# A change to a kernel

A Trainium2 kernel in raw Bass for eight cores. Each change is traced through the code before it is run; then its result is given, and at the end why.

## The inputs

From the reference program:

~~~python
kernel_name = 'mk_adj_resnorm_d1_adj_r2_348090'
_drawn_inputs = setup_inputs
def setup_inputs(seed: int=0):
    np.random.seed(seed)
    _w = jnp.asarray
    def _rec_inputs():
        import jax
        import jax.numpy as jnp
        _gk = jax.random.key(seed)
        x = -9.806e-05 + 1 * jax.random.normal(jax.random.fold_in(_gk, 1), (8192, 128), jnp.float32)
        _w = (1.0 + jnp.arange(8192, dtype=jnp.float32)) ** (-0.5)
        _w = _w / _w.mean()
        _pij = jnp.clip(0.00195312 * _w[:, None] * _w[None, :], 0.0, 1.0)
        _a = jax.random.uniform(jax.random.fold_in(_gk, 2), (8192, 8192)) < _pij
        _a = jnp.logical_or(_a, jnp.eye(8192, dtype=bool))
        _af = _a.astype(jnp.float32)
        adj = _af
        return (x, adj)
    x, adj = _rec_inputs()
    def _L0_gnn_setup():
        import jax, jax.numpy as jnp
        import numpy as np
        N, F_IN, HEADS, F_OUT = (2048, 128, 4, 32)
        DENSITY = 0.05
        key = jax.random.key(seed)
        k_x, k_adj, k_w, k_as, k_ad, k_b = jax.random.split(key, 6)
        x = jax.random.normal(k_x, (N, F_IN), dtype=jnp.float32)
        adj = (jax.random.uniform(k_adj, (N, N)) < DENSITY).astype(jnp.float32)
        adj = jnp.maximum(adj, jnp.eye(N, dtype=jnp.float32))
        weight = jax.random.normal(k_w, (HEADS * F_OUT, F_IN), dtype=jnp.float32) * 0.1
        att_src = jax.random.normal(k_as, (1, HEADS, F_OUT), dtype=jnp.float32) * 0.1
        att_dst = jax.random.normal(k_ad, (1, HEADS, F_OUT), dtype=jnp.float32) * 0.1
        bias = jax.random.normal(k_b, (HEADS * F_OUT,), dtype=jnp.float32) * 0.1
        return {'x': x, 'adj_matrix': adj, 'weight': weight, 'att_src': att_src, 'att_dst': att_dst, 'bias': bias}
    _L0_gnn_all = _L0_gnn_setup()
    _L0_gnn_in = {k: v for k, v in _L0_gnn_all.items() if k in ('weight', 'att_src', 'att_dst', 'bias')}
    del _L0_gnn_all
    return {'x': x, 'adj': adj, 'L0_gnn_weight': _L0_gnn_in['weight'], 'L0_gnn_att_src': _L0_gnn_in['att_src'], 'L0_gnn_att_dst': _L0_gnn_in['att_dst'], 'L0_gnn_bias': _L0_gnn_in['bias']}
def setup_inputs(seed=0):
    import zlib
    import numpy as np
    out = dict(_drawn_inputs(seed))
    spreads = {}
    factors = {}
    for name, (base, spread) in spreads.items():
        noise = np.random.default_rng([zlib.crc32(name.encode()), seed]).standard_normal(out[name].shape)
        drawn = base * np.exp(spread * noise) if base else spread * noise
        out[name] = jnp.asarray(drawn.astype(out[name].dtype))
    for name, factor in factors.items():
        out[name] = (out[name] * factor).astype(out[name].dtype)
    return out
~~~

## The kernel

This version passes the check below.

~~~python
from contextlib import ExitStack
import numpy as np
import concourse.bass as bass
from concourse import mybir
ALU = mybir.AluOpType
ACT = mybir.ActivationFunctionType
AX = mybir.AxisListType
F32 = mybir.dt.float32
I32 = mybir.dt.int32
F16 = mybir.dt.float16
BF16 = mybir.dt.bfloat16
F8 = mybir.dt.float8e4
P = 128
NCORES = 8
STEEP = 2.0 ** 30
FEATURE_SCALE = 2.0 ** 15
LEAK = 0.2
EPS = 1e-5
RING = 8
ROUND = 1
CHUNK = 8
PIECE = 8
VALS = 3
EARLY_STEPS = 4
HIGH_LAG = 1
LOW_LAG = 2
PART = 2
LAST_BY_TILE = 4
CUT = 2.0 ** -6
GROUPS = ((0, 1), (1, 2), (2, 4), (4, 8))
PE_ORDER = "p0 s0 d0 z s1 d1 s2 s3 d2 s4 d3 s5 s6 s7 p1 t b p2 p3 p4 p5 p6 p7".split()
ACT_ORDER = "p0 d0 d1 d2 d3 c0 p1 c1 p2 e0 c2 p3 e1 p4 h0 p5 h1 p6 p7 c3 e2 h2 e3 q h3".split()
DVE_ORDER = ("l0 l1 l2 z l3 t0 l4 f0 l5 c0 c1 l6 l7 a f2 b c2 t1 g f3 f4 r1 k0 f5 k1 w0 f6 n0 m0 m1 t2 n1 c3 x0 k2 r2 w1 x1 n2 "
             "t3 f7 m2 k3 r3 m3 n3 w2 w3 x2 x3").split()
ROW_HEADS = (3, 2, 1, 0)
EARLY_ROUNDS = 4
AHEAD = 4
LEFT_OUT = 6
EARLY_LEFT = 4
BY_POOL = ()
ACT_HEADS = (2, 3, 2, 3, 2, 3, 2, 3)
FIRST_HEADS = (2, 3, 2, 2, 2, 2, 2, 2)
def gat_resnorm(nc, xT, x_own, adj, w_nat_in, w_t_in, att_src, att_dst, bias, out):
    K, N = xT.shape
    ND = x_own.shape[0]
    HEADS, FO = att_src.shape[1], att_src.shape[2]
    HF = HEADS * FO
    EXT = HF + 2 * HEADS
    NT, DT = N // P, ND // P
    NR, NCH, NPIECE = NT // ROUND, NT // CHUNK, 2 * NT // PIECE
    V = FO + 1
    HALF = 2 * V
    SPAN = 2 * HALF
    ROW = HEADS * V
    MERGED, LAST = HEADS - 1, HEADS - 1
    SHARED = MERGED * V
    FIRST_KIND = SHARED + HALF
    SECOND_KIND = FIRST_KIND + SHARED
    SUMS = SECOND_KIND + FIRST_KIND
    BANK = 512
    PER_BANK = BANK // EXT
    NH = ND // BANK
    NPART = DT // PART
    assert K == P and HF == P and ND == CHUNK * P and HEADS == 4 and SUMS <= BANK and DT == 8 and LEFT_OUT % PART == 0
    assert NCH == 8 and HEADS * NT <= 256 and EXT <= 136
    assert RING == NCH and NT % RING == 0 and ROUND == 1 and LAST_BY_TILE <= RING
    with ExitStack() as ctx:
        def sb(name, shape, dt=F32):
            return ctx.enter_context(nc.sbuf_tensor(name, shape, dt))
        def sem(name):
            return ctx.enter_context(nc.semaphore(name))
        ps = ctx.enter_context(nc.psum_tensor("ps", [P, DT, BANK], F32))
        feat = sb("feat", [P, NT, HEADS, SPAN], F16)
        x_cols = sb("x_cols", [P, NCH, ND])
        masks = sb("masks", [P, RING, HEADS, ND], F8)
        hs = sb("hs", [P, NT, EXT])
        d_rows = sb("d_rows", [P, HEADS, ND])
        val = sb("val", [P, VALS, PIECE * HF])
        s_all = sb("s_all", [P, NT, HEADS])
        wgt = sb("wgt", [P, 2, NT, HEADS])
        wgt_n = sb("wgt_n", [P, 2, NT, HEADS])
        w_s16 = sb("w_s16", [P, HEADS], BF16)
        w_abs = sb("w_abs", [P, HF + HEADS])
        x_max = sb("x_max", [P, NCH])
        size_w = sb("size_w", [P, HEADS])
        slack_w = sb("slack_w", [P, HEADS])
        ref_s = sb("ref_s", [P, HEADS])
        d_rel = sb("d_rel", [P, DT, HEADS])
        q_own = sb("q_own", [P, DT, HEADS + 1])
        part_max = sb("part_max", [P, HEADS + 1])
        row_max = sb("row_max", [HEADS + 1, 1])
        diag_max = sb("diag_max", [HEADS + 1, HEADS + 1])
        glob = sb("glob", [P, HEADS + 1])
        head_size = sb("head_size", [P, HEADS])
        inv_size = sb("inv_size", [P, HEADS])
        ident = sb("ident", [P, P])
        ones = sb("ones", [P, P])
        head_mask = sb("head_mask", [P, HEADS])
        w_nat = sb("w_nat", [P, K])
        att = sb("att", [P, 2])
        att_cols = sb("att_cols", [P, 8])
        w_ext = sb("w_ext", [P, EXT])
        w_rep = sb("w_rep", [P, HEADS, P])
        xb = sb("xb", [P, DT, HF])
        bias_rows = sb("bias_rows", [P, HF])
        inv_den = sb("inv_den", [P, DT, HEADS])
        stats = sb("stats", [P, DT, 6])
        mean_var = sb("mean_var", [P, DT, 2])
        var_eps = sb("var_eps", [P, DT])
        rstd = sb("rstd", [P, DT])
        minus_half = sb("minus_half", [P, DT])
        minus_mean = sb("minus_mean", [P, DT])
        shift = sb("shift", [P, DT])
        a_f8 = x_cols[:, :, :].bitcast(F8).rearrange("p c (j n) -> p (c j) n", n=ND)
        a_words = a_f8.bitcast(I32)
        m_words = masks[:, :, :, :].bitcast(I32)
        x16 = x_cols[:, :, :].bitcast(BF16).rearrange("p c (n k) -> p c n k", k=2)[:, :, :, 1]
        h_of = hs[:, :, 0:HF].rearrange("p t (h f) -> p t h f", h=HEADS)
        s_of = hs[:, :, HF:HF + HEADS]
        d_of = hs[:, 0:DT, HF + HEADS:EXT]
        wgt_s = w_rep[:, :, :].rearrange("p h (a b) -> p (h a b)", a=1).rearrange("p (k t h) -> p k t h", k=2, h=HEADS)
        hs_flat = hs[:, :, :].rearrange("p t k -> p (t k)")
        both_kinds = {True: ps[:, :, 0:2 * FIRST_KIND].rearrange("p t (q c) -> p t q c", q=2),
                      False: ps[:, :, 0:2 * ROW].rearrange("p t (q c) -> p t q c", q=2)}
        y = hs_flat[:, 0:DT * HF].rearrange("p (t k) -> p t k", t=DT)
        main_rows = hs_flat[:, DT * HF:DT * (HF + FIRST_KIND)].rearrange("p (t k) -> p t k", t=DT)
        main = main_rows.rearrange("p t (h v) -> p t h v", h=HEADS + 1)
        by_level = feat[:, :, :, :].rearrange("p t h (l k v) -> p t l k h v", l=2, k=2)
        by_kind = feat[:, :, :, :].rearrange("p t h (l k v) -> p l k t h v", l=2, k=2)
        rough = ps[:, 7, 0:HEADS * NT]
        att_psum = ps[:, 7, 0:2 * HEADS]
        w_sums = ps[:, 6, 0:HF + HEADS]
        max_rows = ps[0:HEADS + 1, 6, 0:P]
        max_all = ps[:, 6, P:P + HEADS + 1]
        w_in = sem("w_in")
        w_t_there = sem("w_t_there")
        first_half_in = sem("first_half_in")
        att_in = sem("att_in")
        x_in = [sem(f"x_in{c}") for c in range(NCH)]
        own_in = sem("own_in")
        consts = sem("consts")
        w_psum = sem("w_psum")
        w_ready = sem("w_ready")
        att_ready = sem("att_ready")
        rel_ready = sem("rel_ready")
        d_rel_ready = sem("d_rel_ready")
        q_ready = sem("q_ready")
        proj_psum = sem("proj_psum")
        hs_copied = sem("hs_copied")
        d_psum = sem("d_psum")
        d_copied = sem("d_copied")
        x_maxed = sem("x_maxed")
        rough_psum = sem("rough_psum")
        s_ready = sem("s_ready")
        prep = sem("prep")
        max_psum = sem("max_psum")
        exps = sem("exps")
        wgt_ready = sem("wgt_ready")
        val_ready = sem("val_ready")
        high_done = sem("high_done")
        rest_done = sem("rest_done")
        den_done = sem("den_done")
        den_step = sem("den_step")
        den_by_pool = sem("den_by_pool")
        adj_in = [sem(f"adj_in{r}") for r in range(RING // ROUND)]
        cmp_s = sem("cmp_s")
        cmp_v = sem("cmp_v")
        wanted_done = sem("wanted_done")
        masks_ready = sem("masks_ready")
        tile_used = sem("tile_used")
        sums_done = sem("sums_done")
        epi = sem("epi")
        xb_ready = sem("xb_ready")
        residual_done = sem("residual_done")
        stats_done = sem("stats_done")
        mv_ready = sem("mv_ready")
        rstd_step = sem("rstd_step")
        shift_ready = sem("shift_ready")
        norm_by_scalar = sem("norm_by_scalar")
        norm_by_vector = sem("norm_by_vector")
        stored = sem("stored")
        def group_of(jt):
            return next(g for g, (first, end) in enumerate(GROUPS) if first * CHUNK <= jt < end * CHUNK)
        def act_heads(i):
            return FIRST_HEADS[i] if i < len(FIRST_HEADS) else ACT_HEADS[i % len(ACT_HEADS)]
        def by_scalar(i):
            return sum(act_heads(j) > 0 for j in range(i + 1))
        def rows_needed(h):
            return (ROW_HEADS.index(h) + 1) * NH
        def part(k):
            return slice(k * PART, (k + 1) * PART)
        def piece(n):
            return slice(n // 2 * PIECE, (n // 2 + 1) * PIECE), n % 2, val[:, n % VALS, :].rearrange(
                "p (t h f) -> p t h f", t=PIECE, h=HEADS)
        def columns(tiles, level, kind):
            first = level * HALF + kind * V
            return feat[:, tiles, :, first:first + FO]
        def pieces_at(i):
            n = i // 4 + 2
            return (n,) if i >= 8 and i % 4 == 0 and n < NPIECE else ()
        block = ctx.enter_context(nc.Block())
        @block.sync
        def _(sp):
            sp.dma_start(w_nat[:, :], w_nat_in).then_inc(w_in, 16)
            half = CHUNK * P // 2
            sp.dma_start(x_cols[:, 0, 0:half], xT[:, 0:half]).then_inc(first_half_in, 16)
            sp.dma_start(x_cols[:, 0, half:2 * half], xT[:, half:2 * half]).then_inc(x_in[0], 16)
            for c in range(1, NCH):
                sp.dma_start(x_cols[:, c, :], xT[:, c * CHUNK * P:(c + 1) * CHUNK * P]).then_inc(x_in[c], 16)
            sp.wait_ge(adj_in[RING - 1], 16)
            sp.dma_start(xb[:, :, :], x_own.rearrange("(t p) k -> p t k", p=P)).then_inc(own_in, 16)
            sp.dma_start(bias_rows[:, :], bias.rearrange("(a n) -> a n", a=1).to_broadcast([P, HF])).then_inc(own_in, 16)
            for k in range(NPART):
                if k < NPART - 1:
                    sp.wait_ge(norm_by_scalar, k + 1)
                else:
                    sp.wait_ge(norm_by_vector, 1)
                sp.dma_start(out[k * PART * P:(k + 1) * PART * P, :].rearrange("(t p) k -> p t k", p=P),
                             y[:, part(k), :]).then_inc(stored, 16)
            sp.wait_ge(stored, 16 * NPART)
        @block.gpsimd
        def _(gp):
            gp.memset(ident[:, :], 0.0).then_inc(consts, 1)
            gp.memset(head_mask[:, :], 0.0).then_inc(consts, 1)
            gp.memset(ones[:, :], 1.0).then_inc(consts, 1)
            gp.memset(minus_half[:, :], -0.5).then_inc(consts, 1)
            gp.wait_ge(consts, 4)
            gp.affine_select(out=head_mask[:, :], in_=head_mask[:, :], compare_op=ALU.is_gt, fill=1.0,
                             base=0, pattern=[[FO, HEADS]], channel_multiplier=-1).then_inc(consts, 1)
            gp.affine_select(out=ident[:, :], in_=ident[:, :], compare_op=ALU.not_equal, fill=1.0,
                             base=0, pattern=[[-1, P]], channel_multiplier=1).then_inc(consts, 1)
            gp.wait_ge(consts, 6)
            gp.affine_select(out=head_mask[:, :], in_=head_mask[:, :], compare_op=ALU.is_gt, fill=0.0,
                             base=FO, pattern=[[FO, HEADS]], channel_multiplier=-1).then_inc(consts, 1)
            def load_edges(r):
                slot = r * ROUND % RING
                if r < RING // ROUND:
                    c = slot // (RING // 2)
                    gp.wait_ge(proj_psum, c + 1)
                    gp.wait_ge(x_maxed, c + 1)
                    gp.wait_ge(rough_psum, c + 1)
                    if r == 0:
                        gp.wait_ge(d_psum, HEADS * NH)
                    if r >= AHEAD:
                        gp.wait_ge(adj_in[r - AHEAD], 16)
                else:
                    gp.wait_ge(tile_used, (r + 1) * ROUND - RING)
                gp.dma_start(a_f8[:, slot:slot + ROUND, :],
                             adj[r * ROUND * P:(r + 1) * ROUND * P, :].rearrange("(j p) n -> p j n", p=P)
                             ).then_inc(adj_in[slot // ROUND], 16)
            for r in range(RING // ROUND):
                load_edges(r)
            for r in range(RING // ROUND, NR):
                load_edges(r)
            gp.wait_ge(masks_ready, NR)
            gp.wait_ge(own_in, 32)
            gp.tensor_tensor(xb[:, :, :], xb[:, :, :],
                             bias_rows[:, :].rearrange("p (a n) -> p a n", a=1).to_broadcast([P, DT, HF]),
                             ALU.add).then_inc(xb_ready, 1)
            def residual(k):
                gp.wait_ge(epi, (k + 1) * 6)
                gp.tensor_tensor(y[:, part(k), :], y[:, part(k), :], xb[:, part(k), :], ALU.add).then_inc(residual_done, 1)
            def power(k):
                gp.wait_ge(mv_ready, k + 1)
                gp.tensor_scalar(var_eps[:, part(k)], mean_var[:, part(k), 1], EPS, 1.0, ALU.add, ALU.mult).then_inc(rstd_step, 1)
                if k < NPART - 1:
                    gp.tensor_scalar(minus_mean[:, part(k)], mean_var[:, part(k), 0], -1.0, 1.0, ALU.mult, ALU.mult)
                gp.wait_ge(rstd_step, 2 * k + 1)
                gp.tensor_tensor(rstd[:, part(k)], var_eps[:, part(k)], minus_half[:, part(k)], ALU.pow).then_inc(rstd_step, 1)
                if k < NPART - 1:
                    gp.wait_ge(rstd_step, 2 * k + 2)
                    gp.tensor_tensor(shift[:, part(k)], minus_mean[:, part(k)], rstd[:, part(k)], ALU.mult).then_inc(shift_ready, 1)
            gp.wait_ge(xb_ready, 1)
            residual(0)
            residual(1)
            power(0)
            residual(2)
            power(1)
            power(2)
            power(3)
        @block.tensor
        def _(pe):
            pe.wait_ge(w_in, 16)
            pe.wait_ge(att_ready, 1)
            pe.matmul(att_psum, w_nat[:, :], att_cols[:, :], start=True, stop=True).then_inc(w_psum, 1)
            pe.wait_ge(w_t_there, 16)
            pe.wait_ge(w_ready, 1)
            def sums_of_weights(_):
                pe.wait_ge(w_ready, 4)
                pe.matmul(w_sums, ones[:, :], w_abs[:, :], start=True, stop=True).then_inc(w_psum, 1)
            def rough_terms(c):
                pe.wait_ge(x_in[c], 16)
                if c == 0:
                    pe.wait_ge(w_ready, 3)
                for t in range(CHUNK):
                    place = (c * CHUNK + t) * HEADS
                    mm = pe.matmul(rough[:, place:place + HEADS], x16[:, c, t * P:(t + 1) * P], w_s16[:, :],
                                   start=True, stop=True)
                mm.then_inc(rough_psum, 1)
            def project(c):
                if c == 0:
                    pe.wait_ge(first_half_in, 16)
                else:
                    pe.wait_ge(x_in[c], 16)
                if c == 1:
                    pe.wait_ge(d_copied, HEADS * NH)
                if c >= 2:
                    pe.wait_ge(hs_copied, c - 1)
                for t in range(CHUNK):
                    if c == 0 and t == CHUNK // 2:
                        pe.wait_ge(x_in[c], 16)
                    bank, place = 3 * (c % 2) + t // PER_BANK, t % PER_BANK * EXT
                    mm = pe.matmul(ps[:, bank, place:place + EXT], x_cols[:, c, t * P:(t + 1) * P], w_ext[:, :],
                                   start=True, stop=True)
                mm.then_inc(proj_psum, 1)
            def destination_rows(k):
                if k == 0:
                    pe.wait_ge(w_ready, 3)
                for half in range(NH):
                    n = k * NH + half
                    if n >= 3:
                        pe.wait_ge(d_copied, n - 2)
                    pe.matmul(ps[:, 3 + n % 3, :], w_rep[:, ROW_HEADS[k], :], x_cols[:, 0, half * BANK:(half + 1) * BANK],
                              start=True, stop=True).then_inc(d_psum, 1)
            def turn_largest(_):
                pe.wait_ge(prep, 2)
                pe.transpose(max_rows, part_max[:, :], ident[:, :]).then_inc(max_psum, 1)
            def spread_largest(_):
                pe.wait_ge(prep, 4)
                pe.matmul(max_all, ones[0:HEADS + 1, :], diag_max[:, :], start=True, stop=True).then_inc(max_psum, 1)
            for what in PE_ORDER:
                {"s": rough_terms, "z": sums_of_weights, "p": project, "d": destination_rows, "t": turn_largest, "b": spread_largest}[what[0]](
                    int(what[1:] or 0))
            def products(jt, t):
                slot, nodes, own = jt % RING, slice(t * P, (t + 1) * P), t < LEFT_OUT
                merged = MERGED if own else HEADS
                for h in range(merged):
                    for level in range(2):
                        pe.matmul(both_kinds[own][:, t, :, h * V:(h + 1) * V], masks[:, slot, h, nodes],
                                  feat[:, jt, h, level * HALF:(level + 1) * HALF].rearrange("p (k v) -> p k v", k=2),
                                  start=jt == 0 and h == 0 and level == 0, stop=False, skip_group_check=True)
                if own:
                    pe.matmul(ps[:, t, SHARED:FIRST_KIND], masks[:, slot, LAST, nodes], by_level[:, jt, :, 0, LAST, :],
                              start=False, stop=False, skip_group_check=True)
                    pe.matmul(ps[:, t, SECOND_KIND + SHARED:SUMS], a_f8[:, RING + slot, nodes], by_level[:, jt, :, 1, LAST, :],
                              start=False, stop=False, skip_group_check=True)
                place = SECOND_KIND if own else 2 * ROW
                for level in range(2):
                    mm = pe.matmul(ps[:, t, place:place + merged * V], a_f8[:, slot, nodes], by_level[:, jt, level, 1, 0:merged, :],
                                   start=False, stop=jt == NT - 1 and level == 1, skip_group_check=True)
                if jt == NT - 1:
                    mm.then_inc(sums_done, 1)
                elif t == DT - 1:
                    mm.then_inc(tile_used, 1)
            def tile_ready(jt):
                if jt % ROUND == 0:
                    pe.wait_ge(masks_ready, jt // ROUND + 1)
                if jt % PIECE == 0:
                    pe.wait_ge(rest_done, 2 * (jt // PIECE) + 2)
                    for g, (first, _) in enumerate(GROUPS):
                        if jt == first * CHUNK:
                            if g in BY_POOL:
                                pe.wait_ge(den_by_pool, BY_POOL.index(g) + 1)
                            else:
                                pe.wait_ge(den_done, 2 * (g + 1))
            pe.wait_ge(hs_copied, NCH)
            pe.wait_ge(prep, 5)
            for jt in range(NT - LAST_BY_TILE):
                tile_ready(jt)
                for t in range(DT):
                    products(jt, t)
            for t in range(DT):
                for jt in range(NT - LAST_BY_TILE, NT):
                    if t == 0:
                        tile_ready(jt)
                    products(jt, t)
        @block.scalar
        def _(act):
            with nc.allow_non_contiguous_dma(reason="two columns of 128 values"):
                act.dma_start(att[:, 0:1], att_src.rearrange("a h (f o) -> (a h f) o", o=1)).then_inc(att_in, 16)
                act.dma_start(att[:, 1:2], att_dst.rearrange("a h (f o) -> (a h f) o", o=1)).then_inc(att_in, 16)
            act.dma_start(w_ext[:, 0:HF], w_t_in).then_inc(w_t_there, 16)
            def compare(i):
                if i >= RING:
                    act.wait_ge(tile_used, i - RING + 1)
                act.wait_ge(s_ready, group_of(i) + 1)
                if i == 0:
                    act.wait_ge(d_copied, HEADS * NH)
                for h in range(act_heads(i)):
                    op = act.activation(masks[:, i % RING, h, :], d_rows[:, h, :], ACT.Relu,
                                        bias=s_all[:, i, h:h + 1], saturate=False)
                op.then_inc(cmp_s, 1)
            def high(n):
                tiles, kind, v = piece(n)
                act.wait_ge(val_ready, n + 1)
                act.activation(columns(tiles, 0, kind), v, ACT.Copy).then_inc(high_done, 1)
            def copy_projected(c):
                act.wait_ge(proj_psum, c + 1)
                for b, first in enumerate(range(0, CHUNK, PER_BANK)):
                    n = min(PER_BANK, CHUNK - first)
                    op = act.activation(hs[:, c * CHUNK + first:c * CHUNK + first + n, :],
                                        ps[:, 3 * (c % 2) + b, 0:n * EXT].rearrange("p (t k) -> p t k", t=n), ACT.Copy)
                op.then_inc(hs_copied, 1)
            def copy_row(k):
                for half in range(NH):
                    n = k * NH + half
                    act.wait_ge(d_psum, n + 1)
                    act.activation(d_rows[:, ROW_HEADS[k], half * BANK:(half + 1) * BANK], ps[:, 3 + n % 3, :],
                                   ACT.Copy).then_inc(d_copied, 1)
            def exponentials(g):
                tiles = slice(GROUPS[g][0] * CHUNK, GROUPS[g][1] * CHUNK)
                act.wait_ge(rel_ready, g + 1)
                act.activation(wgt[:, 0, tiles, :], s_of[:, tiles, :], ACT.Exp, scale=1.0 / STEEP)
                act.activation(wgt[:, 1, tiles, :], s_of[:, tiles, :], ACT.Exp, scale=LEAK / STEEP).then_inc(exps, 1)
            def own_exponentials(_):
                act.wait_ge(d_rel_ready, 1)
                act.activation(q_own[:, :, 0:HEADS], d_rel[:, :, :], ACT.Exp, scale=(1.0 - LEAK) / STEEP)
                act.activation(q_own[:, :, HEADS], d_rel[:, :, LAST], ACT.Exp, scale=(1.0 - LEAK) / STEEP).then_inc(q_ready, 1)
            act.preload_act_table(ACT.Exp)
            for what in ACT_ORDER:
                {"p": copy_projected, "d": copy_row,
                 "e": exponentials, "q": own_exponentials, "h": high, "c": compare}[what[0]](int(what[1:] or 0))
            for i in range(EARLY_STEPS, NT):
                compare(i)
                for n in pieces_at(i - HIGH_LAG):
                    high(n)
            for k in range(NPART - 1):
                act.wait_ge(shift_ready, k + 1)
                for t in range(part(k).start, part(k).stop):
                    op = act.activation(y[:, t, :], y[:, t, :], ACT.Identity, bias=shift[:, t:t + 1], scale=rstd[:, t:t + 1])
                op.then_inc(norm_by_scalar, 1)
        @block.vector
        def _(dve):
            dve.wait_ge(att_in, 32)
            dve.wait_ge(consts, 7)
            dve.tensor_scalar(att_cols[:, 0:HEADS], head_mask[:, :], att[:, 0:1], STEEP, ALU.mult, ALU.mult)
            dve.tensor_scalar(att_cols[:, HEADS:8], head_mask[:, :], att[:, 1:2], STEEP, ALU.mult, ALU.mult).then_inc(att_ready, 1)
            dve.wait_ge(w_psum, 1)
            dve.tensor_copy(w_ext[:, HF:EXT], att_psum).then_inc(w_ready, 1)
            dve.tensor_copy(w_s16[:, :], att_psum[:, 0:HEADS]).then_inc(w_ready, 1)
            dve.tensor_copy(w_rep[:, :, :], att_psum[:, HEADS:8].rearrange("p (h o) -> p h o", o=1)
                            .to_broadcast([P, HEADS, P])).then_inc(w_ready, 1)
            dve.wait_ge(w_t_there, 16)
            dve.wait_ge(w_ready, 1)
            dve.tensor_reduce(w_abs[:, :], w_ext[:, 0:HF + HEADS].rearrange("p (k o) -> p k o", o=1), AX.X, ALU.max,
                              apply_absolute_value=True).then_inc(w_ready, 1)
            def sizes(_):
                dve.wait_ge(w_psum, 2)
                dve.tensor_reduce(size_w[:, :], w_sums[:, 0:HF].rearrange("p (h f) -> p h f", h=HEADS), AX.X, ALU.max)
                dve.tensor_scalar(slack_w[:, :], w_sums[:, HF:HF + HEADS], CUT, None, ALU.mult).then_inc(w_ready, 1)
            rows_there = set()
            def comparison(i, h):
                if h not in rows_there:
                    dve.wait_ge(d_copied, rows_needed(h))
                    rows_there.add(h)
                return dve.tensor_scalar(masks[:, i % RING, h, :], d_rows[:, h, :],
                                         s_all[:, i, h:h + 1], 0.0, ALU.add, ALU.is_gt, saturate=False)
            early = set()
            def compare_last_head(i):
                dve.wait_ge(s_ready, group_of(i) + 1)
                comparison(i, HEADS - 1)
                early.add(i)
            def compare(i):
                if i >= RING:
                    dve.wait_ge(tile_used, i - RING + 1)
                dve.wait_ge(s_ready, group_of(i) + 1)
                for h in range(act_heads(i), HEADS - (i in early)):
                    op = comparison(i, h)
                op.then_inc(cmp_v, 1)
            def keep_edges(r):
                first = r * ROUND
                slots = slice(first % RING, first % RING + ROUND)
                dve.wait_ge(cmp_v, first + ROUND)
                dve.wait_ge(cmp_s, by_scalar(first + ROUND - 1))
                dve.wait_ge(adj_in[first % RING // ROUND], 16 * (first // RING + 1))
                edges = a_words[:, slots, :].rearrange("p j (a w) -> p j a w", a=1).to_broadcast([P, ROUND, HEADS, ND // 4])
                dve.tensor_tensor(m_words[:, slots, :, :], m_words[:, slots, :, :], edges,
                                  ALU.bitwise_and).then_inc(wanted_done, 1)
            def keep_left_out(r):
                first = r * ROUND
                slots = slice(first % RING, first % RING + ROUND)
                if r == 0:
                    dve.wait_ge(proj_psum, 4)
                    dve.wait_ge(rough_psum, 4)
                dve.wait_ge(wanted_done, r + 1)
                words = slice(0, LEFT_OUT * P // 4)
                dve.tensor_tensor(a_words[:, slice(RING + slots.start, RING + slots.stop), words], a_words[:, slots, words],
                                  m_words[:, slots, LAST, words], ALU.bitwise_xor).then_inc(masks_ready, 1)
            def multiply(n):
                tiles, kind, v = piece(n)
                if n >= VALS:
                    dve.wait_ge(rest_done, n - VALS + 1)
                dve.tensor_tensor(v, h_of[:, tiles, :, :],
                                  wgt_n[:, kind, tiles, :].rearrange("p t (h o) -> p t h o", o=1)
                                  .to_broadcast([P, PIECE, HEADS, FO]), ALU.mult).then_inc(val_ready, 1)
            def low(n):
                tiles, kind, v = piece(n)
                dve.wait_ge(high_done, n + 1)
                dve.tensor_tensor(columns(tiles, 1, kind), v, columns(tiles, 0, kind), ALU.subtract).then_inc(rest_done, 1)
            def terms(g):
                tiles = slice(GROUPS[g][0] * CHUNK, GROUPS[g][1] * CHUNK)
                dve.wait_ge(hs_copied, GROUPS[g][1])
                dve.tensor_copy(s_all[:, tiles, :], s_of[:, tiles, :]).then_inc(s_ready, 1)
            def relative(g):
                n = (GROUPS[g][1] - GROUPS[g][0]) * CHUNK
                tiles = slice(GROUPS[g][0] * CHUNK, GROUPS[g][1] * CHUNK)
                dve.wait_ge(s_ready, g + 1)
                dve.tensor_tensor(s_of[:, tiles, :], s_all[:, tiles, :],
                                  ref_s[:, :].rearrange("p (a h) -> p a h", a=1).to_broadcast([P, n, HEADS]),
                                  ALU.subtract).then_inc(rel_ready, 1)
            def weights(g):
                n = (GROUPS[g][1] - GROUPS[g][0]) * CHUNK
                tiles = slice(GROUPS[g][0] * CHUNK, GROUPS[g][1] * CHUNK)
                last = by_kind[:, :, :, tiles, :, FO]
                dve.wait_ge(exps, g + 1)
                for kind in range(2):
                    op = dve.scalar_tensor_tensor(out=wgt_n[:, kind, tiles, :], in0=wgt[:, kind, tiles, :],
                                                  scalar=FEATURE_SCALE,
                                                  in1=inv_size[:, :].rearrange("p (a h) -> p a h", a=1)
                                                  .to_broadcast([P, n, HEADS]), op0=ALU.mult, op1=ALU.mult)
                op.then_inc(wgt_ready, 1)
                if g in BY_POOL:
                    dve.wait_ge(wgt_ready, g + 1)
                    return
                for kind in range(2):
                    op = dve.tensor_scalar(last[:, 0, kind, :, :], wgt[:, kind, tiles, :], FEATURE_SCALE, None, ALU.mult)
                op.then_inc(den_done, 1)
                dve.wait_ge(den_done, 2 * g + 1)
                for kind in range(2):
                    op = dve.scalar_tensor_tensor(out=last[:, 1, kind, :, :], in0=wgt[:, kind, tiles, :],
                                                  scalar=FEATURE_SCALE, in1=last[:, 0, kind, :, :],
                                                  op0=ALU.mult, op1=ALU.subtract)
                op.then_inc(den_done, 1)
                dve.wait_ge(wgt_ready, g + 1)
            def largest(c):
                if c == 0:
                    dve.wait_ge(first_half_in, 16)
                dve.wait_ge(x_in[c], 16)
                dve.tensor_reduce(x_max[:, c:c + 1], x_cols[:, c, :], AX.X, ALU.max,
                                  apply_absolute_value=True).then_inc(x_maxed, 1)
            def maxima(_):
                dve.wait_ge(rough_psum, NCH)
                dve.tensor_reduce(part_max[:, 0:HEADS], rough.rearrange("p (t h) -> p h t", h=HEADS), AX.X,
                                  ALU.max).then_inc(prep, 1)
                dve.wait_ge(x_maxed, NCH)
                dve.tensor_reduce(part_max[:, HEADS:HEADS + 1], x_max[:, :], AX.X, ALU.max).then_inc(prep, 1)
            def maxima_of_all(_):
                dve.wait_ge(max_psum, 1)
                dve.tensor_reduce(row_max[:, :], max_rows, AX.X, ALU.max).then_inc(prep, 1)
                dve.wait_ge(prep, 3)
                dve.tensor_scalar(diag_max[:, :], ident[0:HEADS + 1, 0:HEADS + 1], row_max[:, 0:1], None,
                                  ALU.mult).then_inc(prep, 1)
            def references(_):
                dve.wait_ge(max_psum, 2)
                dve.tensor_copy(glob[:, :], max_all).then_inc(prep, 1)
                dve.wait_ge(prep, 5)
                dve.wait_ge(w_ready, 5)
                dve.scalar_tensor_tensor(out=ref_s[:, :], in0=slack_w[:, :], scalar=glob[:, HEADS:HEADS + 1],
                                         in1=glob[:, 0:HEADS], op0=ALU.mult, op1=ALU.add).then_inc(prep, 1)
                dve.tensor_scalar(head_size[:, :], size_w[:, :], glob[:, HEADS:HEADS + 1], 1e-30, ALU.mult,
                                  ALU.max).then_inc(prep, 1)
                dve.wait_ge(prep, 7)
                relative(0)
                dve.reciprocal(inv_size[:, :], head_size[:, :]).then_inc(prep, 1)
                dve.tensor_tensor(d_rel[:, :, :], d_of, ref_s[:, :].rearrange("p (a h) -> p a h", a=1)
                                  .to_broadcast([P, DT, HEADS]), ALU.add).then_inc(d_rel_ready, 1)
                dve.wait_ge(prep, 8)
            for what in DVE_ORDER:
                {"t": terms, "r": relative, "w": weights, "m": multiply, "x": low, "c": compare, "k": keep_edges, "n": keep_left_out,
                 "l": largest, "z": sizes, "f": compare_last_head, "a": maxima, "b": maxima_of_all, "g": references}[what[0]](int(what[1:] or 0))
            EPI = 6
            def attention(k):
                tiles = part(k)
                dve.wait_ge(sums_done, tiles.stop)
                if k == 0:
                    dve.wait_ge(q_ready, 1)
                own = tiles.start < LEFT_OUT
                n = HEADS + own
                first = both_kinds[own][:, tiles, 0, :].rearrange("p t (h v) -> p t h v", h=n)
                dve.tensor_tensor(main[:, tiles, 0:n, :], first,
                                  q_own[:, tiles, 0:n].rearrange("p t (h o) -> p t h o", o=1)
                                  .to_broadcast([P, PART, n, V]), ALU.mult).then_inc(epi, 1)
                place = SECOND_KIND if own else 2 * ROW
                dve.wait_ge(epi, k * EPI + 1)
                dve.tensor_tensor(main_rows[:, tiles, 0:n * V], main_rows[:, tiles, 0:n * V], ps[:, tiles, place:place + n * V],
                                  ALU.add).then_inc(epi, 1)
                place, columns = (FIRST_KIND, SHARED) if own else (ROW, ROW)
                dve.wait_ge(epi, k * EPI + 2)
                if own:
                    dve.tensor_tensor(main[:, tiles, LAST, :], main[:, tiles, LAST, :], main[:, tiles, HEADS, :], ALU.add)
                dve.tensor_tensor(main_rows[:, tiles, 0:columns], main_rows[:, tiles, 0:columns],
                                  ps[:, tiles, place:place + columns], ALU.subtract).then_inc(epi, 1)
                dve.wait_ge(epi, k * EPI + 3)
                dve.reciprocal(inv_den[:, tiles, :], main[:, tiles, 0:HEADS, FO]).then_inc(epi, 1)
                dve.wait_ge(epi, k * EPI + 4)
                dve.tensor_tensor(inv_den[:, tiles, :], inv_den[:, tiles, :],
                                  head_size[:, :].rearrange("p (a h) -> p a h", a=1).to_broadcast([P, PART, HEADS]),
                                  ALU.mult).then_inc(epi, 1)
                dve.wait_ge(epi, k * EPI + 5)
                dve.tensor_tensor(y[:, tiles, :].rearrange("p t (h f) -> p t h f", h=HEADS),
                                  main[:, tiles, 0:HEADS, 0:FO],
                                  inv_den[:, tiles, :].rearrange("p t (h o) -> p t h o", o=1)
                                  .to_broadcast([P, PART, HEADS, FO]), ALU.mult).then_inc(epi, 1)
            def residual_last():
                tiles = part(NPART - 1)
                dve.wait_ge(epi, NPART * EPI)
                dve.wait_ge(xb_ready, 1)
                dve.tensor_tensor(y[:, tiles, :], y[:, tiles, :], xb[:, tiles, :], ALU.add).then_inc(residual_done, 1)
            def moments(k):
                tiles = part(k)
                dve.wait_ge(residual_done, k + 1)
                for t in range(tiles.start, tiles.stop):
                    op = dve.bn_stats(stats[:, t, :], y[:, t, :])
                op.then_inc(stats_done, 1)
                dve.wait_ge(stats_done, k + 1)
                for t in range(tiles.start, tiles.stop):
                    op = dve.bn_aggr(mean_var[:, t, :], stats[:, t, :])
                op.then_inc(mv_ready, 1)
            def normalise_last():
                dve.wait_ge(rstd_step, 2 * NPART)
                for t in range(part(NPART - 1).start, part(NPART - 1).stop):
                    op = dve.tensor_scalar(y[:, t, :], y[:, t, :], mean_var[:, t, 0:1], rstd[:, t:t + 1],
                                           ALU.subtract, ALU.mult)
                op.then_inc(norm_by_vector, 1)
            for i in range(EARLY_STEPS, NT):
                compare(i)
                if i - 2 >= EARLY_LEFT:
                    keep_left_out(i - 2)
                if i > EARLY_ROUNDS:
                    keep_edges(i - 1)
                for n in pieces_at(i - LOW_LAG):
                    low(n)
                for n in pieces_at(i):
                    multiply(n)
            keep_edges(NT - 1)
            keep_left_out(NT - 2)
            keep_left_out(NT - 1)
            for k in range(NPART):
                if k >= 2:
                    moments(k - 2)
                if k == NPART - 1:
                    moments(k - 1)
                attention(k)
            residual_last()
            moments(NPART - 1)
            normalise_last()
def kernel(x, adj, L0_gnn_weight, L0_gnn_att_src, L0_gnn_att_dst, L0_gnn_bias):
    import concourse.bacc as bacc
    from concourse.bass_utils import run_bass_kernel_spmd
    x, adj, weight = np.asarray(x), np.asarray(adj), np.asarray(L0_gnn_weight)
    rows = x.shape[0] // NCORES
    shared = {"in_w_nat": weight, "in_w_t": np.ascontiguousarray(weight.T), "in_att_src": np.asarray(L0_gnn_att_src),
              "in_att_dst": np.asarray(L0_gnn_att_dst), "in_bias": np.asarray(L0_gnn_bias)}
    in_maps = []
    for core in range(NCORES):
        own = slice(core * rows, (core + 1) * rows)
        x_c = np.roll(x, -core * rows, axis=0)
        in_maps.append({"in_xT": np.ascontiguousarray(x_c.T), "in_x_own": np.ascontiguousarray(x[own]),
                        "in_adj": np.roll(np.ascontiguousarray(adj[:, own]), -core * rows, axis=0), **shared})
    nc = bacc.Bacc("TRN2", target_bir_lowering=False, num_devices=NCORES)
    names = ["xT", "x_own", "adj", "w_nat", "w_t", "att_src", "att_dst", "bias"]
    args = [nc.dram_tensor("in_" + n, in_maps[0]["in_" + n].shape, mybir.dt.from_np(in_maps[0]["in_" + n].dtype), kind="ExternalInput").ap()
            for n in names]
    out = nc.dram_tensor("out_rows", (rows, x.shape[1]), F32, kind="ExternalOutput").ap()
    gat_resnorm(nc, *args, out)
    r = run_bass_kernel_spmd(nc, in_maps, core_ids=list(range(NCORES)))
    return np.concatenate([r.results[core]["out_rows"] for core in range(NCORES)], axis=0)
~~~

## The check

Each version is built for the chip and then run in the instruction-level simulator with its race detector on. The run must end, and the outputs must be finite and agree with the reference within bounds. A version can fail by a data race, a semaphore race, a deadlock, NaN or inf, wrong values, a read of memory that it has not written, or a refusal by the build. The simulator fills memory that was never written with NaN and refuses most reads of bytes that still belong to an earlier tile.

## Change 1, to the kernel above

~~~diff
--- before.py
+++ after.py
@@ -61,6 +61,7 @@
     PER_BANK = BANK // EXT
     NH = ND // BANK
     NPART = DT // PART
+    assert NPART == 4
     assert K == P and HF == P and ND == CHUNK * P and HEADS == 4 and SUMS <= BANK and DT == 8 and LEFT_OUT % PART == 0
     assert NCH == 8 and HEADS * NT <= 256 and EXT <= 136
     assert RING == NCH and NT % RING == 0 and ROUND == 1 and LAST_BY_TILE <= RING
@@ -111,6 +112,9 @@
         minus_half = sb("minus_half", [P, DT])
         minus_mean = sb("minus_mean", [P, DT])
         shift = sb("shift", [P, DT])
+        std = sb("std", [P, DT])
+        eps = sb("eps", [P, 1])
+        att_rows = w_abs[0:2, 0:HF]
         a_f8 = x_cols[:, :, :].bitcast(F8).rearrange("p c (j n) -> p (c j) n", n=ND)
         a_words = a_f8.bitcast(I32)
         m_words = masks[:, :, :, :].bitcast(I32)
@@ -129,6 +133,7 @@
         by_kind = feat[:, :, :, :].rearrange("p t h (l k v) -> p l k t h v", l=2, k=2)
         rough = ps[:, 7, 0:HEADS * NT]
         att_psum = ps[:, 7, 0:2 * HEADS]
+        att_turned = ps[:, 6, 0:2]
         w_sums = ps[:, 6, 0:HF + HEADS]
         max_rows = ps[0:HEADS + 1, 6, 0:P]
         max_all = ps[:, 6, P:P + HEADS + 1]
@@ -136,6 +141,7 @@
         w_t_there = sem("w_t_there")
         first_half_in = sem("first_half_in")
         att_in = sem("att_in")
+        att_psum_in = sem("att_psum_in")
         x_in = [sem(f"x_in{c}") for c in range(NCH)]
         own_in = sem("own_in")
         consts = sem("consts")
@@ -175,6 +181,8 @@
         stats_done = sem("stats_done")
         mv_ready = sem("mv_ready")
         rstd_step = sem("rstd_step")
+        std_ready = sem("std_ready")
+        last_rstd = sem("last_rstd")
         shift_ready = sem("shift_ready")
         norm_by_scalar = sem("norm_by_scalar")
         norm_by_vector = sem("norm_by_vector")
@@ -232,6 +240,7 @@
             gp.wait_ge(consts, 6)
             gp.affine_select(out=head_mask[:, :], in_=head_mask[:, :], compare_op=ALU.is_gt, fill=0.0,
                              base=FO, pattern=[[FO, HEADS]], channel_multiplier=-1).then_inc(consts, 1)
+            gp.memset(eps[:, :], EPS).then_inc(consts, 1)
             def load_edges(r):
                 slot = r * ROUND % RING
                 if r < RING // ROUND:
@@ -263,25 +272,24 @@
             def power(k):
                 gp.wait_ge(mv_ready, k + 1)
                 gp.tensor_scalar(var_eps[:, part(k)], mean_var[:, part(k), 1], EPS, 1.0, ALU.add, ALU.mult).then_inc(rstd_step, 1)
-                if k < NPART - 1:
-                    gp.tensor_scalar(minus_mean[:, part(k)], mean_var[:, part(k), 0], -1.0, 1.0, ALU.mult, ALU.mult)
+                gp.tensor_scalar(minus_mean[:, part(k)], mean_var[:, part(k), 0], -1.0, 1.0, ALU.mult, ALU.mult)
                 gp.wait_ge(rstd_step, 2 * k + 1)
                 gp.tensor_tensor(rstd[:, part(k)], var_eps[:, part(k)], minus_half[:, part(k)], ALU.pow).then_inc(rstd_step, 1)
-                if k < NPART - 1:
-                    gp.wait_ge(rstd_step, 2 * k + 2)
-                    gp.tensor_tensor(shift[:, part(k)], minus_mean[:, part(k)], rstd[:, part(k)], ALU.mult).then_inc(shift_ready, 1)
+                gp.wait_ge(rstd_step, 2 * k + 2)
+                gp.tensor_tensor(shift[:, part(k)], minus_mean[:, part(k)], rstd[:, part(k)], ALU.mult).then_inc(shift_ready, 1)
             gp.wait_ge(xb_ready, 1)
             residual(0)
             residual(1)
             power(0)
             residual(2)
             power(1)
-            power(2)
-            power(3)
         @block.tensor
         def _(pe):
+            pe.wait_ge(consts, 7)
+            pe.wait_ge(att_in, 32)
+            pe.transpose(att_turned, att_rows[:, :], ident[0:2, 0:2]).then_inc(att_psum_in, 1)
             pe.wait_ge(w_in, 16)
-            pe.wait_ge(att_ready, 1)
+            pe.wait_ge(att_ready, 2)
             pe.matmul(att_psum, w_nat[:, :], att_cols[:, :], start=True, stop=True).then_inc(w_psum, 1)
             pe.wait_ge(w_t_there, 16)
             pe.wait_ge(w_ready, 1)
@@ -376,9 +384,8 @@
                     products(jt, t)
         @block.scalar
         def _(act):
-            with nc.allow_non_contiguous_dma(reason="two columns of 128 values"):
-                act.dma_start(att[:, 0:1], att_src.rearrange("a h (f o) -> (a h f) o", o=1)).then_inc(att_in, 16)
-                act.dma_start(att[:, 1:2], att_dst.rearrange("a h (f o) -> (a h f) o", o=1)).then_inc(att_in, 16)
+            act.dma_start(att_rows[0:1, :], att_src.rearrange("a h f -> a (h f)")).then_inc(att_in, 16)
+            act.dma_start(att_rows[1:2, :], att_dst.rearrange("a h f -> a (h f)")).then_inc(att_in, 16)
             act.dma_start(w_ext[:, 0:HF], w_t_in).then_inc(w_t_there, 16)
             def compare(i):
                 if i >= RING:
@@ -424,15 +431,27 @@
                 compare(i)
                 for n in pieces_at(i - HIGH_LAG):
                     high(n)
-            for k in range(NPART - 1):
+            act.preload_act_table(ACT.Sqrt)
+            def normalise(k):
                 act.wait_ge(shift_ready, k + 1)
                 for t in range(part(k).start, part(k).stop):
                     op = act.activation(y[:, t, :], y[:, t, :], ACT.Identity, bias=shift[:, t:t + 1], scale=rstd[:, t:t + 1])
                 op.then_inc(norm_by_scalar, 1)
+            def deviation(k):
+                act.wait_ge(mv_ready, k + 1)
+                act.activation(std[:, part(k)], mean_var[:, part(k), 1], ACT.Sqrt, bias=eps[:, 0:1]).then_inc(std_ready, 1)
+            act.wait_ge(consts, 8)
+            normalise(0)
+            normalise(1)
+            deviation(2)
+            normalise(2)
+            deviation(3)
         @block.vector
         def _(dve):
-            dve.wait_ge(att_in, 32)
+            dve.wait_ge(att_psum_in, 1)
             dve.wait_ge(consts, 7)
+            dve.tensor_copy(att[:, :], att_turned).then_inc(att_ready, 1)
+            dve.wait_ge(att_ready, 1)
             dve.tensor_scalar(att_cols[:, 0:HEADS], head_mask[:, :], att[:, 0:1], STEEP, ALU.mult, ALU.mult)
             dve.tensor_scalar(att_cols[:, HEADS:8], head_mask[:, :], att[:, 1:2], STEEP, ALU.mult, ALU.mult).then_inc(att_ready, 1)
             dve.wait_ge(w_psum, 1)
@@ -569,6 +588,13 @@
                 {"t": terms, "r": relative, "w": weights, "m": multiply, "x": low, "c": compare, "k": keep_edges, "n": keep_left_out,
                  "l": largest, "z": sizes, "f": compare_last_head, "a": maxima, "b": maxima_of_all, "g": references}[what[0]](int(what[1:] or 0))
             EPI = 6
+            def shift_of_third():
+                tiles = part(2)
+                dve.wait_ge(std_ready, 1)
+                dve.reciprocal(rstd[:, tiles], std[:, tiles]).then_inc(last_rstd, 1)
+                dve.wait_ge(last_rstd, 1)
+                dve.scalar_tensor_tensor(out=shift[:, tiles], in0=mean_var[:, tiles, 0], scalar=-1.0, in1=rstd[:, tiles],
+                                         op0=ALU.mult, op1=ALU.mult).then_inc(shift_ready, 1)
             def attention(k):
                 tiles = part(k)
                 dve.wait_ge(sums_done, tiles.stop)
@@ -580,6 +606,8 @@
                 dve.tensor_tensor(main[:, tiles, 0:n, :], first,
                                   q_own[:, tiles, 0:n].rearrange("p t (h o) -> p t h o", o=1)
                                   .to_broadcast([P, PART, n, V]), ALU.mult).then_inc(epi, 1)
+                if k == NPART - 1:
+                    shift_of_third()
                 place = SECOND_KIND if own else 2 * ROW
                 dve.wait_ge(epi, k * EPI + 1)
                 dve.tensor_tensor(main_rows[:, tiles, 0:n * V], main_rows[:, tiles, 0:n * V], ps[:, tiles, place:place + n * V],
@@ -617,24 +645,14 @@
                     op = dve.bn_aggr(mean_var[:, t, :], stats[:, t, :])
                 op.then_inc(mv_ready, 1)
             def normalise_last():
-                dve.wait_ge(rstd_step, 2 * NPART)
-                for t in range(part(NPART - 1).start, part(NPART - 1).stop):
+                tiles = part(3)
+                dve.wait_ge(std_ready, 2)
+                dve.reciprocal(rstd[:, tiles], std[:, tiles]).then_inc(last_rstd, 1)
+                dve.wait_ge(last_rstd, 2)
+                for t in range(tiles.start, tiles.stop):
                     op = dve.tensor_scalar(y[:, t, :], y[:, t, :], mean_var[:, t, 0:1], rstd[:, t:t + 1],
                                            ALU.subtract, ALU.mult)
                 op.then_inc(norm_by_vector, 1)
-            for i in range(EARLY_STEPS, NT):
-                compare(i)
-                if i - 2 >= EARLY_LEFT:
-                    keep_left_out(i - 2)
-                if i > EARLY_ROUNDS:
-                    keep_edges(i - 1)
-                for n in pieces_at(i - LOW_LAG):
-                    low(n)
-                for n in pieces_at(i):
-                    multiply(n)
-            keep_edges(NT - 1)
-            keep_left_out(NT - 2)
-            keep_left_out(NT - 1)
             for k in range(NPART):
                 if k >= 2:
                     moments(k - 2)
~~~

### Trace

1. The diff, hunk by hunk.
   - Hunk 1: `assert NPART == 4`.
   - Hunk 2: new SBUF tensors `std` [128, 8] and `eps` [128, 1]; view `att_rows` on `w_abs[0:2, 0:HF]`.
   - Hunk 3: view `att_turned` on PSUM bank 6, columns 0:2.
   - Hunks 4-5: semaphores `att_psum_in`, `std_ready`, `last_rstd`.
   - Hunk 6: Pool memset of `eps`, increment 8 of `consts`.
   - Hunk 7: `power` loses its conditions, and `power(2)`, `power(3)` go.
   - Hunk 8: PE transposes `att_rows` into bank 6; its matmul waits `att_ready` 2.
   - Hunk 9: the two attention DMAs write rows instead of columns.
   - Hunk 10: ACT gets `normalise`, `deviation` and a Sqrt table preload.
   - Hunk 11: DVE copies `att` out of PSUM.
   - Hunks 12-13: `shift_of_third` on DVE, called inside `attention(3)`.
   - Hunk 14: `normalise_last` is rewritten; the loop `for i in range(EARLY_STEPS, NT)` on DVE and the three trailing calls are removed.

2. Constants and space. DT = 8 and PART = 2 give NPART = 4, so the assert holds. Does the SBUF still fit? The large tensors: `feat` 64*4*132*2 = 67584, `x_cols` 32768, `masks` 32768, `hs` 64*136*4 = 34816, `d_rows` 16384, `val` 12288, together 196608. `s_all`, `wgt`, `wgt_n` add 5120, giving 201728. `w_rep`, `xb`, `w_ext`, `bias_rows` add 7200, giving 208928. `ident`, `ones`, `w_nat` add 1536 and `w_abs` 528, giving 210992. The remaining small tensors come to 1072 bytes, giving 212064. The usable space is about 208 KiB. The addition is 36 bytes; rounding every tensor up to 32 bytes would put the total at about 212352. That is tight, but it fits.

3. Attention start. Is `att_rows` written before the transpose? ACT issues two DMAs, each `.then_inc(att_in, 16)`, and PE waits `att_in` 32, the full count of both. `ident` is complete at `consts` 6, and PE waits 7. The operand is [2, 128] fp32, the identity [2, 2] and the output [128, 2] in PSUM: the shapes agree and TensorE writes PSUM.

4. Does a later writer of `w_abs` collide with this read? DVE's `tensor_reduce(w_abs[:, :], ...)` follows DVE's own waits on `att_psum_in` 1 and `w_psum` 1, both after the transpose. Bank 6 is next written by `w_sums`, after `w_ready` 4, which comes after DVE's copy of `att_turned`. `att_psum` lies in bank 7, and its matmul waits `att_ready` 2. No collision remains.

5. `att_ready`: the copy raises it to 1, DVE waits 1, and the second `tensor_scalar` raises it to 2. The order of the first `tensor_scalar` before the second is queue order on DVE, whose queue is strict FIFO. PE's wait of 2 cannot be met by the copy alone.

6. `consts`: can a wait of 7 be met by the new eighth increment while the final `head_mask` select is unfinished? Both come from Pool. Each Q7 core runs its instructions in FIFO order, and an instruction completes only when all eight cores are done; the memset cannot be done on every core before the select is. The seventh increment is the select's. ACT reads `eps` only after `act.wait_ge(consts, 8)`.

7. Tail handshakes, taken by themselves. `power(0)` and `power(1)` raise `rstd_step` to 4 and `shift_ready` to 2. ACT's `normalise(0)` and `normalise(1)` wait 1 and 2. `deviation(2)` waits `mv_ready` 3, given by `moments(2)`, which DVE runs before `attention(3)`. It raises `std_ready` to 1; `shift_of_third` then raises `last_rstd` to 1 and `shift_ready` to 3. That third increment follows ACT's wait of 2, so two engines do not race on this semaphore. `deviation(3)` gives `std_ready` 2, on which `normalise_last` waits. The tail closes, provided DVE reaches it with `sums_done` arriving.

8. The removed loop. The lines that go are `compare(i)`, `keep_left_out(i - 2)`, `keep_edges(i - 1)`, `low(n)`, `multiply(n)` for i from 4 to 63, then `keep_edges(NT - 1)`, `keep_left_out(NT - 2)` and `keep_left_out(NT - 1)`. Is the work called elsewhere? `DVE_ORDER` holds `c0`-`c3`, `k0`-`k3`, `n0`-`n3`, `m0`-`m3` and `x0`-`x3`. The tokens `f4`-`f7` compute just the last head of tiles 4-7. No `+` line restores the loop, and the text after it is `for k in range(NPART):`.

9. Semaphore totals that DVE can now give. `cmp_v`: 4. `wanted_done`: 4. `masks_ready`, incremented only in `keep_left_out`: 4. `val_ready`: 4, from `m0`-`m3`. `rest_done`: 4, from `x0`-`x3`.

10. PE by hand. At jt = 0, `masks_ready` 1, `rest_done` 2 and `den_done` 2 arrive from the ordered list. jt = 0, 1, 2, 3 run with `masks_ready` 1 to 4, and `tile_used` ends at 4. At jt = 4, `pe.wait_ge(masks_ready, jt // ROUND + 1)` needs 5. Its only incrementer, DVE, has no further call of `keep_left_out`. PE stops.

11. The other queues. DVE leaves the ordered list and enters `attention(0)`: `dve.wait_ge(sums_done, tiles.stop)` needs 2. `sums_done` is incremented only at `jt == NT - 1`, which PE never reaches, so DVE stops. Pool loads r = 8 to 11 and stops at `tile_used` 5. ACT runs `compare(4)` to `compare(9)`, the last needing `tile_used` 2; then `pieces_at(8)` gives n = 4, and `high(4)` waits `val_ready` 5 against a total of 4. ACT stops. SP waits `norm_by_scalar` 1. Every queue is held for ever.

12. Does another fault come before the stop? ACT's `compare(8)` and `compare(9)` overwrite mask slots 0 and 1 only after `tile_used` 1 and 2. Pool's reload of `a_f8` slots 0-3 waits `tile_used` 1 to 4, which follow DVE's edge work through `masks_ready`. No unordered access appears on this prefix. The final output is never stored, so values are not compared.

13. Weighing. The attention transpose, the shared `w_abs` bytes, the `eps` memset and the new normalisation chain all close. The deciding fault is the lost DVE main loop: PE waits for `masks_ready` 5 while the total is 4, and DVE waits for `sums_done` 2, on every schedule. The forecast is a deadlock.

Verdict before the run: it deadlocks (chance of passing: 2 in 100).

### Result

The version deadlocked.

~~~text
DeadlockException: Deadlock detected!
simulate(): machine quiescent with 41 timeline(s) still parked — deadlock:
  core 0 I-136: parked on SemWait { wait: SyncWait { sync_type: semaphore, id: 150, ant_name: Some("tile_used"), wait_mode: sem_ge_imm, wait_value: Some(5), wait_reg: None }, receive_overhead_ns: 8 }
  core 0 I-5757: parked on SemWait { wait: SyncWait { sync_type: semaphore, id: 132, ant_name: Some("val_ready"), wait_mode: sem_ge_imm, wait_value: Some(5), wait_reg: None }, receive_overhead_ns: 8 }
  core 0 I-6207: parked on SemWait { wait: SyncWait { sync_type: semaphore, id: 151, ant_name: Some("sums_done"), wait_mode: sem_ge_imm, wait_value: Some(2), wait_reg: None }, receive_overhead_ns: 11 }
  core 0 I-66: parked on SemWait { wait: SyncWait { sync_type: semaphore, id: 161, ant_name: Some("norm_by_scalar"), wait_mode: sem_ge_imm, wait_value: Some(1), wait_reg: None }, receive_overhead_ns: 0 }
  core 0 I-775: parked on SemWait { wait: SyncWait { sync_type: semaphore, id: 149, ant_name: Some("masks_ready"), wait_mode: sem_ge_imm, wait_value: Some(5), wait_reg: None }, receive_overhead_ns: 29 }
[cut]
~~~

## Trying a fix

Steps 8 to 11 found this: the message parks waits on `masks_ready` 5, `sums_done` 2, `val_ready` 5, `tile_used` 5 and `norm_by_scalar` 1, as traced; the rest is cut. The repair must restore the Vector loop and its three trailing calls before the attention loop.

~~~diff
--- before.py
+++ after.py
@@ -654,4 +654,17 @@
                                            ALU.subtract, ALU.mult)
                 op.then_inc(norm_by_vector, 1)
+            for i in range(EARLY_STEPS, NT):
+                compare(i)
+                if i - 2 >= EARLY_LEFT:
+                    keep_left_out(i - 2)
+                if i > EARLY_ROUNDS:
+                    keep_edges(i - 1)
+                for n in pieces_at(i - LOW_LAG):
+                    low(n)
+                for n in pieces_at(i):
+                    multiply(n)
+            keep_edges(NT - 1)
+            keep_left_out(NT - 2)
+            keep_left_out(NT - 1)
             for k in range(NPART):
                 if k >= 2:
~~~

The restored calls carry `masks_ready` to 64 and `val_ready` and `rest_done` to 16, so every tile is multiplied and `sums_done` reaches 8. No space is added. The tail now runs for the first time: `shift_ready` 3 follows the wait of 2 through `std_ready` 1, and `std_ready` 2 releases the last part. The remaining risk is a fault in that tail or in the `consts` counts 7 and 8, which looks small. Chance of passing: 90 in 100.

The patched version passed the check.

The run confirms that the removed calls were the whole fault: with them restored, the new Sqrt tail, the attention transpose and the counts of `consts` pass the check together. The patched version was not run on a chip. The patch cures the fault, adds no order beyond the original loop's and gives up nothing the change set out to do. The code shows no other place to mend.

## Why change 1 failed

The rule comes from the code and the message: a wait above the total that its incrementers can give never ends. Before the change, the loop and its three trailing calls brought `masks_ready` to 64 and let every queue go on.

A chip would hang too (not run): the Trainium skill's page on debugging hangs lists unsatisfiable semaphore waits as a cause.

The trace in hindsight. The forecast of a deadlock was right, and steps 8 to 11 decided it.

Step 1 is false in its numbering: "Hunk 14: `normalise_last` is rewritten" names a hunk that does not exist; the diff has 12, and that one is the twelfth. The labels from Hunk 8 on are off as well: the PE transpose belongs to the seventh hunk, the attention DMAs are the eighth, the changes to ACT and the copy of `att` on DVE are both in the ninth, and `shift_of_third` and its call are the tenth and eleventh. Step 2's sum recounts: 212064 plus 36 is 212100 bytes, or 212352 rounded, under the usable space of about 212,800.

The failing run did not reach the Sqrt chain of step 7. The patched version ran it to the end and passed, which agrees with that step's reading of `shift_ready` and `std_ready`.

To carry over. When a change deletes calls that increment semaphores, total each of those semaphores again and compare it with the largest wait left on any queue.
